# A change to a kernel

A Trainium2 kernel in raw Bass. Each change is traced through the code before it is run; then its result is given, and at the end why.

## The inputs

The reference program's inputs, by name, type and shape:

~~~text
x: float32 [64, 32, 256]
cond_2048: float32 [64, 256]
L0_cond_W_ih: float32 [256, 768]
L0_cond_W_hh: float32 [256, 768]
L0_cond_b_ih: float32 [768]
L0_cond_b_hh: float32 [768]
L0_attn_Wq: float32 [2048, 256]
L0_attn_Wk: float32 [2048, 256]
L0_attn_Wv: float32 [2048, 256]
L0_attn_Wo: float32 [256, 2048]
L0_attn_gq: float32 [128]
L0_attn_gk: float32 [128]
L0_cond2_b: float32 [256]
L0_ffn_w_gate: float32 [1024, 256]
L0_ffn_w_up: float32 [1024, 256]
L0_ffn_w_down: float32 [256, 1024]
L0_ffn_ln_weight: float32 [1024]
L1_cond_W_emb: float32 [256, 512]
L1_cond_b_emb: float32 [512]
L1_cond_g_norm: float32 [256]
L1_cond_W_qkv: float32 [256, 768]
L1_cond_g_q: float32 [16]
L1_cond_g_k: float32 [16]
L1_cond_W_out: float32 [256, 256]
L1_attn_gamma: float32 [256]
L1_attn_Wq: float32 [256, 2048]
L1_attn_Wkv: float32 [256, 256]
L1_attn_Wo: float32 [2048, 256]
L1_ffn_w_fc: float32 [1024, 256]
L1_ffn_w_proj: float32 [256, 1024]
~~~

## The kernel

This version passes the check below. Parts that the changes do not touch are left out, as marked.

~~~python
from contextlib import ExitStack
import numpy as np
import concourse.bass as bass
from concourse import mybir
F32 = mybir.dt.float32
BF16 = mybir.dt.bfloat16
I32 = mybir.dt.int32
ALU = mybir.AluOpType
ACT = mybir.ActivationFunctionType
AX = mybir.AxisListType
P = 128
B, T, D = 64, 32, 256
KD = D // P
H, HD = 16, 128
CD = 16
F = 1024
KF = F // P
GB = P // T
NA = 8
HALF = 2
BA = B // NA
TA = BA * T
GA = TA // P
# ... lines 24 to 51 left out
        self.sem, self.per_trip, self.n = sem, per_trip, 0
# ... lines 53 to 61 left out
def layers(nc, io, out):
    with ExitStack() as ctx:
# ... lines 64 to 82 left out
        w_big = sb("w_big", [P, 4, KD * H * HD])
        gru_mem = sb("gru_mem", [P, 2 * H * TA])
# ... lines 85 to 88 left out
        x1_late = w_big[:, 2, 3328:3840].rearrange("p (g n) -> p g n", g=GA)
        x2 = w_big[:, 2, 2048:2560].rearrange("p (g n) -> p g n", g=GA)
# ... lines 91 to 93 left out
        down_q = ffn_mem[:, 2 * F:3 * F].bitcast(BF16).rearrange("p (k n) -> p k n", k=KF)
        ln_row = ffn_mem[:, 3 * F:4 * F]
        fc_t = ffn_mem[:, 0:2 * F].rearrange("p (k n) -> p k n", k=KD)
        proj_t = ffn_mem[:, 2 * F:4 * F].rearrange("p (k n) -> p k n", k=KF)
# ... lines 98 to 102 left out
        psum = ctx.enter_context(nc.psum_tensor("psum", [P, 8, 512], F32))
        def bank(b):
            return psum[:, b, :]
# ... lines 106 to 113 left out
        def carve(area, n):
            o = carve_at[0]
            carve_at[0] += n
            return area[:, o:o + n]
# ... lines 118 to 132 left out
        w5_tmp = [area.rearrange("p (j n) -> p j n", j=GROUP) for area in
# ... lines 134 to 136 left out
        late = W5_PARTS[-1][0]
        rest = work[:, 0:RC]
        rest_abs = work[:, 12800:12800 + RC]
        rest_tmp = [w_big[:, 2, u * GROUP * RC:(u + 1) * GROUP * RC].rearrange("p (j n) -> p j n", j=GROUP) for u in range(2)]
# ... lines 141 to 144 left out
        def w5_piece(q):
            return gru_mem[:, (q - late) * PC:(q - late + 1) * PC] if q >= late else w5[:, q * PC:(q + 1) * PC]
# ... lines 147 to 160 left out
        head_ss = work[:, 9216:9216 + TA]
        p_rows = work[:, 9728:10240]
        att_t = work[:, 10240:10752].rearrange("p (e i) -> p e i", i=T)
        o_t = gru_mem[:, 0:H * TA].rearrange("p (h n) -> p h n", h=H)
# ... lines 165 to 174 left out
        def hidden_bufs(area):
            return (area[:, 0:1024], area[:, 1024:2048], area[:, 2048:2560].bitcast(BF16),
                    area[:, 2560:3072].bitcast(BF16).rearrange("p (f n) -> p f n", f=KF), area[:, 3072:4096])
        hid_of = [hidden_bufs(gru_mem[:, 4096:8192]), hidden_bufs(w_big[:, 3, :])]
        y_max, y_scale, gate_a, up_a = (stats[:, 320 + 4 * j:320 + 4 * j + GA] for j in range(4))
        h_ss, h_ms, h_r, h_max, h_rc, h_f, *h_as = (stats[:, 336 + j:337 + j] for j in range(6 + GA))
        w_all = w_big[:, :, :].rearrange("p w n -> p (w n)")
# ... lines 182 to 206 left out
        NC = GA * 2 * H
        c_ms, c_r, c_tmp = (stats[:, 8 + NC * j:8 + NC * (j + 1)] for j in range(3))
        c_max, c_sum, r_max, r_sum = (stats[:, 208 + 16 * j:224 + 16 * j] for j in range(4))
        l_bn = stats[:, 272:272 + 6 * GA].rearrange("p (g n) -> p g n", g=GA)
        l_mean, l_var, l_d, l_ms, l_r, l_b = (stats[:, 288 + GA * j:288 + GA * (j + 1)] for j in range(6))
        xl = work[:, 8704:9216].rearrange("p (g n) -> p g n", g=GA)
        xl_t = work[:, 9216:9728].rearrange("p (k n) -> p k n", k=KD)
        k_rot = work[:, 9728:10240].rearrange("p (s n) -> p s n", s=2)
        mask_bf = sb("mask_bf", [P, T], BF16)
        p1_t = work[:, 10496:11520].rearrange("p (g n) -> p g n", g=GA)
        r_att = work[:, 11520:12544].rearrange("p (g e j) -> p g e j", g=GA, j=T)
        q_cos = gru_mem[:, 0:4096].rearrange("p (h n) -> p h n", h=H)
        q_sin = gru_mem[:, 4096:8192].rearrange("p (h n) -> p h n", h=H)
        w5_back = [h_all.rearrange("p k b t -> p (k b t)")[:, n * 512:(n + 1) * 512] for n in range(7)] + [w_emb[:, 512:1024]]
        x3_buf = work[:, 12544:13056].rearrange("p (g n) -> p g n", g=GA)
# ... lines 222 to 228 stand in the diff
            (sem(n) for n in ("const_in", "gru_in", "steps_in", "emb_in", "raw_in", "w5_in", "wqk_in", "wv_in", "wo_in", "x_in",
                                      "x2_out", "v_in"))
        v_out = [sem(f"v_out{j}") for j in range(2)]
        v_sum, v_kept = tally("v_sum", 0), tally("v_kept", 0)
        const_on = tally("const_on", 0)
        raw_sum_on, raw_sum_all, prep_step = tally("raw_sum_on", 0), tally("raw_sum_all", 0), tally("prep_step", 0)
        ternary_on = tally("ternary_on", 0)
        shr_top = tally("shr_top", NG)
        shr_pre, shr_raised, shr_cut, rest_on, sq_on, w5_based, w5_on, shr_err, in_step, out_step = \
            (tally(n, k) for n, k in (("shr_pre", 1), ("shr_raised", NG), ("shr_cut", NG), ("rest_on", NG), ("sq_on", NG),
                                      ("w5_based", 1), ("w5_on", 1), ("shr_err", NG), ("in_step", 4), ("out_step", 10)))
        rest_based, rest_set, rest_sq, rest_sum, rest_done = \
            (tally(n, 0) for n in ("rest_based", "rest_set", "rest_sq", "rest_sum", "rest_done"))
        w5_turned, w5_kept = tally("w5_turned", 0), tally("w5_kept", 0)
        bias_in, hid_in, rows_in = sem("bias_in"), sem("hid_in"), sem("rows_in")
# ... lines 244 to 265 left out
        wa_in, wb_in, w_out_in, xc_in, xr_in, y_out = (sem(n) for n in ("wa_in", "wb_in", "w_out_in", "xc_in", "xr_in", "y_out"))
# ... lines 267 to 280 left out
                ("o1_on", BA), ("wo1_sum", GA), ("x3_on", GA)))
        x3_turned, xt2_on, conv2_on, fc_sum, relu_on, h2_on, res_on, pj_sum, y_on = \
            (tally(n, k) for n, k in (
                ("x3_turned", 1), ("xt2_on", 1), ("conv2_on", 2 * T), ("fc_sum", KF), ("relu_on", KF), ("h2_on", KF),
                ("res_on", 1), ("pj_sum", 1), ("y_on", 1)))
        c_step, r_step = tally("c_step", 26), tally("r_step", 11)
        block = ctx.enter_context(nc.Block())
        def x1_of(c):
            return x1 if c % 2 else x1_late
        def hid_bufs(c):
            return hid_of[isinstance(c, int) and c == NA - 1]
        def o1_of(c):
            return o1_first if isinstance(c, int) and c == 0 else o1_t
        def rows_of(c):
            return first_rows if isinstance(c, int) and c == 0 else x_c
# ... lines 296 to 302 stand in the diff
            return 2 if isinstance(c, int) and c == 0 else 4
        def cqk_bank(c, g):
            return 3 - g if isinstance(c, int) and c == 0 else 5
        def cv_out(c, g):
            return bank(2 if isinstance(c, int) and c == 0 else 4)[:, g * D:(g + 1) * D]
        def pj_out(c, g):
            return bank(6 + g)[:, 0:D] if isinstance(c, int) and c == NA - 1 else bank(6)[:, g * D:(g + 1) * D]
        def own_squares(c):
            return isinstance(c, int) and c >= NA - 2
        def co_bank(c):
            return 2 if isinstance(c, int) and c == 0 else 6
        def cw_bank(c):
            return 5 if isinstance(c, int) and c == 0 else 7
        def wo1_bank(g):
            return 3 if g else 5
# ... lines 318 to 323 left out
        def _(sp):
# ... lines 325 to 335 left out
            sp.dma_start(w_big[:, 2, :], io["Wv"]).then_inc(wv_in, 16)
            for j, src in enumerate(("Wq", "Wk")):
                sp.dma_start(w_big[:, j, :], io[src]).then_inc(wqk_in, 16)
            sp.dma_start(w_big[:, 3, :], io["Wo"]).then_inc(wo_in, 16)
# ... lines 340 to 345 left out
            def store_w5(n):
# ... lines 347 to 350 left out
                sp.dma_start(w5_dram[:, begin * PC:end * PC], gru_mem[:, 0:(end - begin) * PC] if begin == late else
# ... lines 352 to 355 left out
            with sp.Fori(0, 10) as pair:
                store_values(pair)
            store_w5(0)
            with sp.Fori(0, 4) as before:
# ... lines 360 to 378 left out
            def chunk(i, tail, ffn):
                if tail:
                    store_x2(i - 2)
                if ffn:
# ... lines 383 to 413 left out
            with sp.Fori(0, NA - 3) as last:
                chunk(last + 2, True, True)
            last_chunk(NA - 1)
            sp.wait_ge(x2_on.sem, GA * NA)
            sp.dma_start(out[:, GA * (NA - 1):GA * NA, :], x2).then_inc(y_out, 16)
            sp.wait_ge(y_out, 16)
# ... lines 420 to 426 left out
            def store(c):
                sp.wait_ge(y_on.sem, c + 1)
                sp.dma_start(out[:, bass.ds(c * GA, GA), :], y_buf).then_inc(y_out, 16)
# ... lines 430 to 432 left out
            with sp.Fori(0, NA - 4) as c:
# ... lines 434 to 441 left out
            for g in range(GA):
                sp.wait_ge(y_on.sem, NA + g)
                sp.dma_start(out[:, GA * (NA - 1) + g:GA * (NA - 1) + g + 1, :], y_buf[:, g:g + 1, :]).then_inc(y_out, 16)
            sp.wait_ge(y_out, (NA + 2) * 16)
        @block.tensor
        def _(pe):
# ... lines 448 to 466 left out
            def value_tile(pair, n, parts=range(KD)):
# ... lines 468 to 472 left out
                for k in parts:
                    for j in range(2):
                        mm = pe.matmul(bank(4 + n)[j * B:(j + 1) * B, :], h_all[:, k, :, 2 * pair + j],
                                       w_big[:, 2, k * H * HD + n * 512:k * H * HD + (n + 1) * 512],
# ... lines 477 to 508 left out
            def qk_tiles(i, u, tiles):
                for n in tiles:
# ... lines 511 to 513 left out
                    for o in range(HP):
                        at = (u * HU + pair * HP + o) * HD
                        for k in range(KD):
                            mm = pe.matmul(bank(n % 2)[:, o * TA:(o + 1) * TA],
                                           w_big[:, s, k * H * HD + at:k * H * HD + at + HD],
# ... lines 519 to 521 left out
            def square_sums(unit, pair):
# ... lines 523 to 525 left out
                for s in range(2):
                    for o in range(HP):
                        r = slice((2 * s + o) * T, (2 * s + o + 1) * T)
                        mm = pe.matmul(bank(2)[r, 0:TA], picks[:, PAIRS - 1 - pair:PAIRS - 1 - pair + T],
                                       sq[:, pair % 2 * 2 + s, o * TA:(o + 1) * TA],
                                       start=(pair == 0), stop=(pair == PAIRS - 1))
                mm.then_inc(pick_sum.sem, 1)
            def turn_squares(unit):
                pe.wait_ge(ss_kept.sem, unit + 1)
                for g in range(GA):
                    mm = pe.transpose(bank(2)[:, TA + g * P:TA + (g + 1) * P], head_ss[:, g * P:(g + 1) * P], ident[:])
# ... lines 537 to 570 left out
            def down_turn(c, g):
# ... lines 572 to 576 left out
                for f in range(KF):
                    mm = pe.transpose(bank_bf(6)[:, f * P:(f + 1) * P], hid_q[:, f * P:(f + 1) * P], ident_bf[:])
                mm.then_inc(hq_turned.sem, 1)
            def down(c, g):
# ... lines 581 to 585 left out
                for f in range(KF):
                    mm = pe.matmul(bank(7)[:, 0:D], hq_t[:, f, :], down_q[:, f, :], start=(f == 0), stop=(f == KF - 1))
                mm.then_inc(down_sum.sem, 1)
            def turn_x1(c):
                pe.wait_ge(x1_on.sem, GA * c + GA)
                for k in range(KD):
                    for g in range(GA):
                        mm = pe.transpose(bank(3)[:, k * TA + g * P:k * TA + (g + 1) * P],
# ... lines 594 to 602 left out
            def turn_yq(c):
                pe.wait_ge(yq_on.sem, c + 1)
                for k in range(KD):
                    for g in range(GA):
                        mm = pe.transpose(bank_bf(7)[:, k * TA + g * P:k * TA + (g + 1) * P],
                                          yq[:, g * D + k * P:g * D + (k + 1) * P], ident_bf[:])
                mm.then_inc(yq_turned.sem, 1)
            def residual(c, groups, heads=range(H)):
                for g in groups:
                    for h in heads:
                        mm = pe.matmul(wo_out(c, g), o_t[:, h, g * P:(g + 1) * P],
                                       w_big[:, 3, h * D:(h + 1) * D], start=(h == 0), stop=(h == H - 1))
                    if heads[-1] == H - 1:
                        mm.then_inc(wo_sum.sem, 1)
            def chunk(i):
                c = i - 1
                first, tail, ffn = i == 0, i >= 2, i >= 1
# ... lines 620 to 628 left out
                if ffn:
# ... lines 630 to 638 left out
                if ffn:
# ... lines 640 to 647 left out
                if ffn:
# ... lines 649 to 676 left out
                if ffn:
# ... lines 678 to 683 left out
                if ffn:
# ... lines 685 to 764 left out
            def turn_w5(tiles):
                for n in tiles:
# ... lines 767 to 814 left out
            def q_heads(c, heads):
                for h in heads:
                    if h == 2:
                        pe.wait_ge(v1_on.sem, c + 1)
                    elif h == 3:
                        pe.wait_ge(kr_on.sem, c + 1)
                    elif h >= 4:
                        pe.wait_ge(q_on.sem, H * c + h - 3)
                    for k in range(KD):
                        mm = pe.matmul(bank((h + 2) % 4)[:, 0:TA], wq1[:, k, h * HD:(h + 1) * HD], xl_t[:, k, :],
                                       start=(k == 0), stop=(k == KD - 1))
                    mm.then_inc(qh_sum.sem, 1)
# ... lines 827 to 835 left out
                                       k_rot[:, s, tok], q[:, :, tok], start=False, stop=(s == 1))
                mm.then_inc(sc_sum.sem, 1)
            def rot_outputs(c, g):
                pe.wait_ge(p1_on.sem, GA * c + g + 1)
                for b in range(GB):
                    n = g * GB + b
                    if n >= 4:
                        pe.wait_ge(o1_on.sem, BA * c + n - 3)
                    rows = slice(b * T, (b + 1) * T)
                    pe.matmul(bank((2 + n) % 4), v1[rows, g, :], p1_t[rows, g, :], start=True, stop=True)\
                        .then_inc(pv1_sum.sem, 1)
            def rot_project(c, g, heads):
                pe.wait_ge(o1_on.sem, BA * c + (BA if g else GB))
                for h in heads:
                    mm = pe.matmul(bank(wo1_bank(g))[:, 0:D], o1_of(c)[:, h, g * P:(g + 1) * P], wo1[:, h, :],
# ... lines 851 to 862 stand in the diff
                for k in range(KD):
                    for g in range(GA):
                        mm = pe.transpose(dst[:, k * TA + g * P:k * TA + (g + 1) * P], src[:, g, k * P:(k + 1) * P], ident[:])
                return mm
            def turn_x3(c):
                pe.wait_ge(x3_on.sem, GA * c + GA)
                channels_first(bank(7), ffn1(c)[0]).then_inc(x3_turned.sem, 1)
            def turn_rows(c):
                pe.wait_ge(xn_on.sem, c + 1)
                if not (isinstance(c, int) and c == 0):
                    pe.wait_ge(cz_on.sem, GA * c)
                channels_first(bank(row_bank(c)), xn).then_inc(xn_turned.sem, 1)
            def pj(c, groups):
                if 0 in groups:
                    pe.wait_ge(h2_on.sem, KF * c + KF)
                for g in groups:
                    for f in range(KF):
                        mm = pe.matmul(pj_out(c, g), h2_t[:, f, g * P:(g + 1) * P], proj_t[:, f, :],
                                       start=(f == 0), stop=(f == KF - 1))
                    if isinstance(c, int) and c == NA - 1:
                        mm.then_inc(pj_sum.sem, 1)
                if GA - 1 in groups and not (isinstance(c, int) and c == NA - 1):
                    mm.then_inc(pj_sum.sem, 1)
            def chunk1(i, cond, rot, ffn, prep, late):
                ci, ni = i + 1, i - 1
                begun = isinstance(i, int) and i == 0
                e = NA - 1
# ... lines 890 to 897 stand in the diff
                    pe.wait_ge(xnt_on.sem, ci + 1)
                    cond_qk(ci, 0)
                if ffn and rot:
                    turn_x3(ni)
                if rot:
                    pe.wait_ge(xlt_on.sem, i + 1)
                    for j in range(2):
                        for k in range(KD):
                            mm = pe.matmul(bank(1)[:, j * TA:(j + 1) * TA], w_kv[:, k, j * HD:(j + 1) * HD], xl_t[:, k, :],
                                           start=(k == 0), stop=(k == KD - 1))
                    mm.then_inc(kv_sum.sem, 1)
                if begun:
                    turn_y(e)
                if cond:
                    pe.wait_ge(cqkv_kept.sem, 3 * ci + 1)
                    cond_qk(ci, 1)
                if rot:
                    for g in range(GA):
                        for k in range(KD):
                            mm = pe.matmul(bank(0)[:, g * HD:(g + 1) * HD], xl_t[:, k, g * P:(g + 1) * P],
                                           w_kv[:, k, 2 * HD:3 * HD], start=(k == 0), stop=(k == KD - 1))
                    mm.then_inc(kv_sum.sem, 1)
                    q_heads(i, range(0, 2))
                if cond:
                    cond_v(ci)
                if begun:
                    q_heads(i, range(2, 4))
                    turn_yq(e)
                    q_heads(i, range(4, 6))
                    pe.wait_ge(yqt_on.sem, e + 1)
                    gate_up(e, 0)
                    q_heads(i, range(6, 9))
# ... lines 930 to 936 stand in the diff
                if begun:
                    gate_up(e, 2)
                    q_heads(i, range(10, 13))
                    gate_up(e, 3)
                    cond_scores(ci, 0)
                    cond_turn(ci, 1)
                    q_heads(i, range(13, H))
                    down_turn(e, 0)
                    rot_scores(i, 0)
                    rot_scores(i, 1)
                    down(e, 0)
                    cond_scores(ci, 1)
                    rot_outputs(i, 0)
                    down_turn(e, 1)
                    down(e, 1)
                    rot_outputs(i, 1)
                    rot_project(i, 0, range(0, 8))
                    pe.wait_ge(x2_on.sem, NA * GA)
                else:
                    if rot:
                        q_heads(i, range(10, 15))
                    if cond:
                        cond_scores(ci, 0)
                    if rot:
                        q_heads(i, (15,))
                    if cond:
                        cond_turn(ci, 1)
                    if rot:
# ... lines 965 to 968 left out
                    if late:
                        pj(ni - 1, (0,))
                    if rot:
                        rot_outputs(i, 0)
                    if late:
                        pj(ni - 1, (1,))
                    if rot:
                        rot_outputs(i, 1)
                        rot_project(i, 0, range(0, 8))
                if cond:
                    if late:
                        pe.wait_ge(y_on.sem, ni)
                    cond_outputs(ci, 0)
                if rot:
                    rot_project(i, 0, range(8, H))
                if cond:
                    cond_project(ci, 0)
                    if rot:
                        rot_project(i, 1, range(0, 5))
                    cond_outputs(ci, 1)
# ... lines 989 to 1000 stand in the diff
                    turn_w5(range(PIECES))
# ... lines 1002 to 1008 stand in the diff
            pe.wait_ge(wqk_in, 16 * 2)
            pe.wait_ge(h_kept.sem, T)
            pe.wait_ge(const_on.sem, 10)
            for n in range(QK_TILES):
                qk_tiles(0, 0, (n,))
                if n % 2 == 0 and n:
                    square_sums(0, n // 2 - 1)
            for n in range(0, 2):
                value_tile(T // 2 - 1, n)
            square_sums(0, 3)
            for n in range(2, V_TILES):
                value_tile(T // 2 - 1, n)
            pe.wait_ge(v_kept.sem, V_TILES * T // 2 - 2)
            pe.wait_ge(wo_in, 16)
            for i in range(NA - 1):
                chunk(i)
            last_chunk(NA - 1)
# ... lines 1026 to 1033 stand in the diff
        @block.scalar
        def _(act):
            for dst, src in ((w_hh, "W_hh"), (taps, "condT")):
                act.dma_start(dst, io[src]).then_inc(hid_in, 16)
            for dst, src in ((h_rows[:, 0, :], "cond_rows"), (ident[:], "ident")):
                act.dma_start(dst, io[src]).then_inc(rows_in, 16)
            act.wait_ge(const_on.sem, 7)
            act.activation(stats[:, 444:445], magic_col[:], ACT.Tanh)
            def keep_values(pair, half):
                for n in (2 * half, 2 * half + 1):
                    act.wait_ge(v_sum.sem, V_TILES * pair + n + 1)
                    if pair or half:
                        act.wait_ge(v_out[n % 2], 32 * (2 * pair + half))
                    act.activation(v_stage[:, n % 2, :], bank(4 + n), ACT.Copy).then_inc(v_kept.sem, 1)
            def absolute(q):
# ... lines 1049 to 1063 left out
            def from_top(n):
                upper = w5_tmp[n % NG][:, HALF:GROUP, :]
                act.wait_ge(shr_raised.sem, n + 1)
                act.activation(upper, upper, ACT.Relu, bias=top_col[:], scale=-1.0).then_inc(shr_top.sem, 1)
# ... lines 1068 to 1101 left out
            def keep_qk(unit, tiles):
                for n in tiles:
# ... lines 1104 to 1127 left out
            def keep_sums(unit):
                act.wait_ge(pick_sum.sem, unit * PAIRS + PAIRS)
                act.activation(head_ss, bank(2)[:, 0:TA], ACT.Identity, bias=head_eps[:]).then_inc(ss_kept.sem, 1)
            def keep_means(unit):
# ... lines 1132 to 1134 left out
                act.activation(qk_ms.rearrange("p (n h o) -> p n o h", n=2 * GA, o=HP),
                               bank(2)[:, TA:2 * TA].rearrange("p (n o x) -> p n o x", n=2 * GA, o=HP)[:, :, :, 0:PAIRS],
# ... lines 1137 to 1160 left out
            def keep_outputs(unit, u, tiles):
                for n in tiles:
# ... lines 1163 to 1190 left out
            def keep_yq(c):
                act.wait_ge(yq_turned.sem, c + 1)
                act.activation(yq_t.rearrange("p k n -> p (k n)"), bank_bf(7)[:, 0:KD * TA], ACT.Copy)\
                    .then_inc(yqt_on.sem, 1)
            def chunk(i):
                c = i - 1
                first, tail, ffn = i == 0, i >= 2, i >= 1
# ... lines 1198 to 1207 left out
                elif ffn:
# ... lines 1209 to 1223 left out
                if ffn:
# ... lines 1225 to 1248 left out
                if ffn:
# ... lines 1250 to 1256 left out
                if ffn:
                    keep_yq(c)
            def last_chunk(i):
# ... lines 1260 to 1282 left out
                row_squares(0)
# ... lines 1284 to 1314 left out
                row_squares(1)
# ... lines 1316 to 1321 left out
            def keep_w5(tiles):
                for n in tiles:
                    act.wait_ge(w5_turned.sem, n + 1)
                    src = bank(n % 2).rearrange("p (j n) -> p j n", j=4)
                    if n < 4:
                        dst = fc_t[:, :, 2 * n * P:(2 * n + 2) * P].rearrange("p k (o n) -> p o k n", o=2)
# ... lines 1328 to 1332 left out
            def row_squares(c):
                act.wait_ge(xc_in, 16 * c + 16)
                for g in range(GA):
                    if not (isinstance(c, int) and c == 0 and g == 0):
                        act.wait_ge(xs_on.sem, GA * c + g)
                    act.activation(square_junk, rows_of(c)[:, g, :], ACT.Square, scale=float(D ** -0.5),
                                   accum_out=x_ms[:, g:g + 1]).then_inc(xs_on.sem, 1)
# ... lines 1340 to 1394 left out
                    act.wait_ge(wo1_sum.sem, GA * c)
                for n in range(g * GB, (g + 1) * GB):
                    act.wait_ge(pv1_sum.sem, BA * c + n + 1)
                    act.activation(o1_of(c)[:, :, n * T:(n + 1) * T], bank((2 + n) % 4).rearrange("p (h i) -> p h i", h=H),
                                   ACT.Copy).then_inc(o1_on.sem, 1)
            def keep_x3(c):
                act.wait_ge(x3_turned.sem, c + 1)
                act.activation(ffn1(c)[1].rearrange("p k n -> p (k n)"), bank(7), ACT.Copy).then_inc(xt2_on.sem, 1)
            def keep_residual(c):
                act.wait_ge(y_out, 16 * c + 16)
                act.activation(y_buf.rearrange("p g n -> p (g n)"), x3_buf.rearrange("p g n -> p (g n)"),
                               ACT.Copy).then_inc(res_on.sem, 1)
            def relus(c, tiles):
                for f in tiles:
# ... lines 1409 to 1415 stand in the diff
            def chunk1(i, cond, rot, ffn, prep, late):
                ci, ni = i + 1, i - 1
                begun = isinstance(i, int) and i == 0
                e = NA - 1
                if rot:
                    act.wait_ge(xl_turned.sem, i + 1)
                    for k in range(KD):
                        ins = act.activation(xl_t[:, k, :], bank(0)[:, k * TA:(k + 1) * TA], ACT.Copy,
                                             scale=cols[:, GM0 + k:GM0 + k + 1])
                    ins.then_inc(xlt_on.sem, 1)
                if cond:
                    keep_cond_qk(ci, 0, 1)
                if ffn and rot:
                    keep_x3(ni)
                if begun:
                    keep_y(e)
                if cond:
                    keep_cond_qk(ci, 1, 2)
                if rot:
                    act.wait_ge(kv_sum.sem, 2 * i + 2)
# ... lines 1436 to 1441 stand in the diff
                    silu(e, 1)
                    hidden_squares(e, 0)
                if cond:
                    keep_cond_turned(ci, 0)
                if begun:
                    silu(e, 2)
                    silu(e, 3)
                    hidden_squares(e, 1)
                if cond:
                    keep_cond_turned(ci, 1)
                if begun:
                    keep_hidden(e, 0)
                if rot:
                    rot_exps(i, 0)
                    rot_exps(i, 1)
                if begun:
                    keep_hidden(e, 1)
                if cond:
                    cond_exps(ci, 0)
                if rot:
                    keep_rot_outputs(i, 0)
                if cond:
                    spread_cond_probs(ci, 0)
                if rot:
                    keep_rot_outputs(i, 1)
                if cond:
# ... lines 1468 to 1490 stand in the diff
                    keep_residual(ni)
            keep_qk(0, range(0, 2))
            squares(GROUPS - 2)
            keep_qk(0, range(2, 4))
            squares(GROUPS - 1)
            keep_qk(0, range(4, QK_TILES))
            act.wait_ge(raw_in, 16 * 3)
            sum_raw(0)
            keep_values(T // 2 - 1, 0)
            act.wait_ge(shr_err.sem, GROUPS)
            keep_sums(0)
            sum_raw(1)
            keep_values(T // 2 - 1, 1)
            sum_raw(2)
            for i in range(NA - 1):
                chunk(i)
# ... lines 1507 to 1514 stand in the diff
        @block.gpsimd
        def _(pool):
            const_on.raised_by(pool.memset(ones[:], 1.0))
            const_on.raised_by(pool.memset(minus_half[:], -0.5))
            const_on.raised_by(pool.memset(magic_col[:], MAGIC))
            const_on.raised_by(pool.memset(top_col[:], MAGIC + QMAX))
            const_on.raised_by(pool.memset(less_col[:], -float(QMAX)))
            const_on.raised_by(pool.memset(rms_eps[:], 1e-6))
            const_on.raised_by(pool.memset(head_eps[:], 1e-5))
            const_on.raised_by(pool.memset(picks[:], 0.0))
            pool.wait_ge(const_on.sem, 8)
            const_on.raised_by(pool.memset(picks[:, PAIRS - 1:PAIRS], 1.0 / HD))
            def times_base(q):
                pool.wait_ge(in_step.sem, in_step.at(q + 1, 0))
# ... lines 1529 to 1536 left out
            for q in range(3, PIECES):
                times_scale(q - 3)
                if q >= late:
                    pool.wait_ge(hid_sum.sem, (q - late + 1) * PC // B + 1)
# ... lines 1541 to 1554 left out
            def chunk(i, tail, ffn):
# ... lines 1556 to 1565 left out
                for g in range(GA):
                    pool.wait_ge(cqkv_kept.sem, 3 * c + g + 1)
                    pool.tensor_tensor(c_sq[:, g, :], c_qk[:, g, :], c_qk[:, g, :], ALU.mult).then_inc(csq_on.sem, 1)
            def norm_rms(c):
                pool.wait_ge(lv_on.sem, c + 1)
                pool.tensor_tensor(l_r, l_ms, minus_half[:, 0:GA], ALU.pow).then_inc(lr_on.sem, 1)
                pool.wait_ge(lr_on.sem, c + 1)
                pool.tensor_tensor(l_b, l_mean, l_r, ALU.mult).then_inc(lb_on.sem, 1)
            def relu_squares(c, tiles):
                for f in (() if own_squares(c) else tiles):
                    pool.wait_ge(relu_on.sem, KF * c + f + 1)
                    pool.tensor_tensor(h2_t[:, f, :], relu[:, f % 2, :], relu[:, f % 2, :], ALU.mult).then_inc(h2_on.sem, 1)
            def chunk1(i, cond, rot, ffn, prep, late):
                if cond:
                    cond_squares(i + 1)
# ... lines 1581 to 1596 stand in the diff
            times_scale(PIECES - 1)
            chunk(0, False, False)
            chunk(1, False, True)
            pool.wait_ge(rest_set.sem, NG + 1)
            rest_done.raised_by(pool.tensor_tensor(blocks(rest), blocks(rest), per_block(rest_scale), ALU.mult))
            with pool.Fori(0, NA - 3) as last:
                chunk(last + 2, True, True)
            head_rms(UNITS - 2)
            hidden_rms(NA - 3, 0)
            hidden_rms(NA - 3, 1)
            row_rms(0)
            cond_squares(0)
            pool.wait_ge(pv_sum.sem, UNITS * PAIRS)
            pads_on.raised_by(pool.memset(c_v, 0.0))
            hidden_rms(NA - 2, 0)
            hidden_rms(NA - 2, 1)
            row_rms(1)
# ... lines 1614 to 1621 stand in the diff
        @block.vector
        def _(dve):
            def link(ins, step=prep_step, trip=0, fill=None):
                step.raised_by(ins)
                if fill is not None:
                    next(fill, None)
                dve.wait_ge(step.sem, step.at(trip, step.n))
            def conv(c, lags, x, y, in_on, halves, conv_on, bias):
                for lag in lags:
                    for k in range(KD):
                        tap = taps[:, k, B - 1 - lag:B - lag]
                        src = x[:, k, :].rearrange("p (b t) -> p b t", t=T)
                        dst = y[:, k, :].rearrange("p (b t) -> p b t", t=T)
                        if lag == 0:
                            if k < halves:
# ... lines 1637 to 1910 left out
            def chunk(i):
                c = i - 1
                first, tail, ffn = i == 0, i >= 2, i >= 1
# ... lines 1914 to 1917 left out
                def conv1(lags):
                    if ffn:
                        conv(c, lags, x_t, y_t, xt_on, 1, conv_on, cols[:, B0:B0 + KD])
# ... lines 1921 to 1937 left out
                if ffn:
# ... lines 1939 to 1958 left out
                if ffn:
                    quantise_y(c, flink)
                    ffn_step.end_trip()
            def last_chunk(i):
# ... lines 1963 to 1972 left out
                def conv1(lags):
                    conv(c, lags, x_t, y_t, xt_on, 1, conv_on, cols[:, B0:B0 + KD])
# ... lines 1975 to 2029 left out
            def conv_last(lags):
                conv(NA - 1, lags, x_t, y_t, xt_on, 1, conv_on, cols[:, B0:B0 + KD])
# ... lines 2032 to 2035 left out
            def film_rows(c, clink):
# ... lines 2037 to 2039 left out
                for j, op in ((0, ALU.mult), (1, ALU.add)):
                    for k in range(KD):
                        src = bank(row_bank(c))[:, k * TA:(k + 1) * TA] if j == 0 else xn_t[:, k, :]
# ... lines 2043 to 2081 left out
            def turn_k(c, rlink):
                dve.wait_ge(kv_sum.sem, 2 * c + 1)
                for j, tabs in enumerate(((cos_k, sin_k2), (sin_k, cos_k2))):
                    for s in range(2):
                        ins = dve.tensor_tensor(by_sequence((k_rot, k_tmp)[j][:, s, :]),
                                                by_sequence(bank(1)[:, j * TA:(j + 1) * TA]),
# ... lines 2088 to 2091 left out
            def turn_q(c, heads):
                for h in heads:
                    dve.wait_ge(qh_sum.sem, H * c + h + 1)
                    src = by_sequence(bank((h + 2) % 4)[:, 0:TA])
# ... lines 2096 to 2110 left out
                rlink(dve.tensor_reduce(r_sum, att1, AX.X, ALU.add))
                rlink(dve.reciprocal(r_sum, r_sum))
                rlink(dve.tensor_tensor(att1, att1, per_row(r_sum, T), ALU.mult))
                dve.transpose(p1_t[:, g, :], att1.rearrange("p e j -> p (e j)")).then_inc(p1_on.sem, 1)
            def add_attention1(c):
                dve.wait_ge(xr_in, 16 * c + 16)
                for g in range(GA):
                    dve.wait_ge(wo1_sum.sem, GA * c + g + 1)
                    dve.tensor_tensor(ffn1(c)[0][:, g, :], bank(wo1_bank(g))[:, 0:D], x_r[:, g, :], ALU.add)\
                        .then_inc(x3_on.sem, 1)
            def chunk1(i, cond, rot, ffn, prep, late):
                ci, ni = i + 1, i - 1
                def clink(ins):
                    link(ins, c_step, ci)
                def rlink(ins):
# ... lines 2126 to 2131 stand in the diff
                e = NA - 1
                def elink(ins):
                    link(ins, hid_step, e)
                def turn_heads(n):
                    for _ in range(2 * n):
                        next(heads, None)
                conv2(range(0, 3))
                if rot:
                    turn_k(i, rlink)
                if begun:
                    quantise_y(e, lambda ins: link(ins, ffn_step, e))
                    ffn_step.end_trip()
                if rot:
                    turn_heads(1)
                if cond:
# ... lines 2147 to 2150 left out
                if begun:
# ... lines 2152 to 2154 left out
                conv2(range(3, 4))
                if begun:
# ... lines 2157 to 2159 left out
                if begun:
# ... lines 2161 to 2163 left out
                conv2(range(4, 7))
                if rot:
# ... lines 2166 to 2168 left out
                if begun:
# ... lines 2170 to 2174 left out
                if rot:
                    rot_soft_out(i, 1, rlink)
                if cond:
                    cond_soft_out(ci, 0, clink)
                if begun:
                    add_ffn(e, 1)
                if rot and not cond:
                    conv2(range(7, T))
                if late:
                    dve.wait_ge(res_on.sem, ni)
                    dve.wait_ge(pj_sum.sem, ni)
                    dve.tensor_tensor(y_buf.rearrange("p g n -> p (g n)"), bank(6),
                                      y_buf.rearrange("p g n -> p (g n)"), ALU.add).then_inc(y_on.sem, 1)
                if cond:
                    cond_soft_in(ci, 1, clink)
                if cond:
                    conv2(range(7, 10))
# ... lines 2192 to 2203 stand in the diff
                if ffn and not cond:
                    dve.wait_ge(y_out, 16 * ni + 16)
                    if rot:
                        dve.wait_ge(pj_sum.sem, ni + 1)
                        dve.tensor_tensor(y_buf.rearrange("p g n -> p (g n)"), bank(6),
                                          ffn1(ni)[0].rearrange("p g n -> p (g n)"), ALU.add).then_inc(y_on.sem, 1)
                    else:
                        for g in range(GA):
                            dve.wait_ge(pj_sum.sem, ni + g + 1)
                            dve.tensor_tensor(y_buf[:, g, :], pj_out(ni, g), ffn1(ni)[0][:, g, :],
                                              ALU.add).then_inc(y_on.sem, 1)
                if rot and cond:
                    if ffn:
                        dve.wait_ge(res_on.sem, ni + 1)
                    add_attention1(i)
                if rot:
                    r_step.end_trip()
            for part in range(2, 5):
                piece_out(PIECES - 2, part)
            errors(GROUPS - 2)
            errors(GROUPS - 1)
            for part in range(5):
                piece_out(PIECES - 1, part)
            rest_group(0)
            rest_group(1)
            for i in range(NA - 1):
                chunk(i)
# ... lines 2231 to 2238 stand in the diff
def trig_tables():
    inv = (1.0 / np.float32(10000.0) ** (np.arange(0, HD, 2, dtype=np.float32) / np.float32(HD))).astype(np.float32)
    angle = np.concatenate([inv, inv])[:, None] * np.arange(T, dtype=np.float32)[None, :]
    cos, sin = np.cos(angle).astype(np.float32), np.sin(angle).astype(np.float32)
    sign = np.where(np.arange(HD) < HD // 2, -1.0, 1.0).astype(np.float32)[:, None]
    scale = np.float32(HD ** -0.5)
    mask = np.where(np.arange(T)[None, :] > (np.arange(P) % T)[:, None], np.float32(NEG), np.float32(0))
    return np.ascontiguousarray(np.stack(
        [mask, cos, sin, cos * scale, sin * sign * scale, -cos * sign * scale, sin * scale], 1).astype(np.float32))
def host_layouts(inp):
    a = {k: np.asarray(v) for k, v in inp.items()}
    x, cond = a["x"], a["cond_2048"]
    def rows(w):
        return np.ascontiguousarray(w.reshape(-1, P, w.shape[1]).transpose(1, 0, 2))
    def flat(w):
# ... lines 2254 to 2308 left out
~~~

## The check

Each version is built for the chip and then run in the instruction-level simulator with its race detector on. The run must end, and the outputs must be finite and agree with the reference within bounds. A version can fail by a data race, a semaphore race, a deadlock, NaN or inf, wrong values, a read of memory that it has not written, or a refusal by the build. The simulator fills memory that was never written with NaN and refuses most reads of bytes that still belong to an earlier tile.

## Change 1, to the kernel above

~~~diff
--- before.py
+++ after.py
@@ -222,7 +222,7 @@
         h2_t = h_all[:, 0].rearrange("p b t -> p (b t)").rearrange("p (f n) -> p f n", f=KF)
         states = h_all[:, 1].rearrange("p b t -> p (b t)")
         x3_t = states[:, 0:512].rearrange("p (k n) -> p k n", k=KD)
-        y3_t = states[:, 512:1024].rearrange("p (k n) -> p k n", k=KD)
+        y3_homes = [area.rearrange("p (k n) -> p k n", k=KD) for area in (states[:, 512:1024], w_big[:, 2, 2048:2560])]
         relu = states[:, 1024:1536].rearrange("p (u n) -> p u n", u=2)
         k_tmp = states[:, 1536:2048].rearrange("p (s n) -> p s n", s=2)
         const_in, gru_in, steps_in, emb_in, raw_in, w5_in, wqk_in, wv_in, wo_in, x_in, x2_out, v_in = \
@@ -296,7 +296,9 @@
         def ffn1(c):
             if isinstance(c, int) and c == NA - 1:
                 return x_c, *(work[:, j * 512:(j + 1) * 512].rearrange("p (k n) -> p k n", k=KD) for j in range(2))
-            return x3_buf, x3_t, y3_t
+            return x3_buf, x3_t, y3_homes[c % 2]
+        def fc_out(c, f):
+            return bank(f % 2)[:, 0:TA] if c >= NA - 2 else bank(6 + f % 2)[:, 0:TA]
         def wo_out(c, g):
             return bank(g)[:, 0:D] if isinstance(c, int) and c == NA - 1 else bank(3)[:, g * D:(g + 1) * D]
         def row_bank(c):
@@ -851,12 +853,16 @@
                                    start=(h == 0), stop=(h == H - 1), skip_group_check=True)
                 if heads[-1] == H - 1:
                     mm.then_inc(wo1_sum.sem, 1)
-            def fc(c):
-                for f in range(KF):
+            def fc(c, tiles=range(KF)):
+                if 0 in tiles:
+                    pe.wait_ge(conv2_on.sem, 2 * T * c + 2 * T)
+                    if c < NA - 2:
+                        pe.wait_ge(xt2_on.sem, c + 2)
+                for f in tiles:
                     if f >= 2:
                         pe.wait_ge(relu_on.sem, KF * c + f - 1)
                     for k in range(KD):
-                        mm = pe.matmul(bank(f % 2)[:, 0:TA], fc_t[:, k, f * P:(f + 1) * P], ffn1(c)[2][:, k, :],
+                        mm = pe.matmul(fc_out(c, f), fc_t[:, k, f * P:(f + 1) * P], ffn1(c)[2][:, k, :],
                                        start=(k == 0), stop=(k == KD - 1))
                     mm.then_inc(fc_sum.sem, 1)
             def channels_first(dst, src):
@@ -890,8 +896,6 @@
                 if isinstance(i, int) and i == 1:
                     pe.wait_ge(w5_kept.sem, PIECES)
                 if rot:
-                    if late:
-                        pe.wait_ge(relu_on.sem, KF * ni)
                     pe.wait_ge(xl_on.sem, i + 1)
                     channels_first(bank(0), xl).then_inc(xl_turned.sem, 1)
                 if cond:
@@ -930,7 +934,10 @@
                     gate_up(e, 1)
                     q_heads(i, range(9, 10))
                 elif rot:
-                    q_heads(i, range(2, 10))
+                    for h in range(2, 10, 2):
+                        q_heads(i, range(h, h + 2))
+                        if late:
+                            fc(ni - 1, range(h - 2, h))
                 if cond:
                     pe.wait_ge(cqkv_kept.sem, 3 * ci + 3)
                     cond_turn(ci, 0)
@@ -989,12 +996,13 @@
                     if rot:
                         rot_project(i, 1, range(5, 10))
                     cond_project(ci, 1)
+                    if rot and not begun:
+                        rot_project(i, 1, range(10, 13))
                 elif rot:
                     rot_project(i, 1, range(H))
                 if rot and not cond:
                     turn_x3(i)
-                if ffn:
-                    pe.wait_ge(conv2_on.sem, 2 * T * ni + 2 * T)
+                if ffn and ni >= NA - 2:
                     fc(ni)
                 if begun:
                     pe.wait_ge(w5_again, 16 * PIECES)
@@ -1002,7 +1010,7 @@
                 if prep:
                     turn_rows(i + 2)
                 if rot and cond:
-                    rot_project(i, 1, range(10, H))
+                    rot_project(i, 1, range(10 if begun else 13, H))
                 if ffn and not cond:
                     pe.wait_ge(y_on.sem, ni)
                     pj(ni, range(GA))
@@ -1026,8 +1034,8 @@
             pe.wait_ge(wb_in, 16 * 2)
             chunk1(0, True, True, False, True, False)
             chunk1(1, True, True, True, True, False)
-            with pe.Fori(0, NA - 4) as last:
-                chunk1(last + 2, True, True, True, True, True)
+            for i in range(2, NA - 2):
+                chunk1(i, True, True, True, True, True)
             chunk1(NA - 2, True, True, True, False, True)
             chunk1(NA - 1, False, True, True, False, True)
             chunk1(NA, False, False, True, False, False)
@@ -1409,7 +1417,7 @@
                     act.wait_ge(fc_sum.sem, KF * c + f + 1)
                     if f >= 2:
                         act.wait_ge(h2_on.sem, KF * c + f - 1)
-                    act.activation(relu[:, f % 2, :], bank(f % 2)[:, 0:TA], ACT.Relu).then_inc(relu_on.sem, 1)
+                    act.activation(relu[:, f % 2, :], fc_out(c, f), ACT.Relu).then_inc(relu_on.sem, 1)
                     if own_squares(c):
                         act.wait_ge(relu_on.sem, KF * c + f + 1)
                         act.activation(h2_t[:, f, :], relu[:, f % 2, :], ACT.Square).then_inc(h2_on.sem, 1)
@@ -1436,6 +1444,8 @@
                     act.activation(v1[:].rearrange("p g n -> p (g n)"), bank(0)[:, 0:GA * HD], ACT.Copy).then_inc(v1_on.sem, 1)
                 if cond:
                     keep_cond_v(ci)
+                if late:
+                    relus(ni - 1, range(KF))
                 if begun:
                     keep_yq(e)
                     silu(e, 0)
@@ -1468,23 +1478,21 @@
                     cond_exps(ci, 1)
                     keep_cond_outputs(ci, 0)
                     spread_cond_probs(ci, 1)
+                if prep and not begun:
+                    row_squares(i + 2)
+                if cond:
                     keep_cond_outputs(ci, 1)
                 if rot and not cond:
                     keep_x3(i)
-                if ffn:
-                    relus(ni, range(0, 2))
-                if prep:
+                if ffn and ni >= NA - 2:
+                    relus(ni, range(KF))
+                if begun:
                     row_squares(i + 2)
-                if begun:
                     keep_w5(range(0, 4))
-                if ffn:
-                    relus(ni, range(2, 4))
                 if prep:
                     scale_rows(i + 2)
                 if begun:
                     keep_w5(range(4, PIECES))
-                if ffn:
-                    relus(ni, range(4, KF))
                 if cond:
                     apply_norm(ci)
                 if ffn and cond:
@@ -1507,8 +1515,8 @@
             last_chunk(NA - 1)
             chunk1(0, True, True, False, True, False)
             chunk1(1, True, True, True, True, False)
-            with act.Fori(0, NA - 4) as last:
-                chunk1(last + 2, True, True, True, True, True)
+            for i in range(2, NA - 2):
+                chunk1(i, True, True, True, True, True)
             chunk1(NA - 2, True, True, True, False, True)
             chunk1(NA - 1, False, True, True, False, True)
             chunk1(NA, False, False, True, False, False)
@@ -1581,16 +1589,12 @@
                 if isinstance(i, int) and i == 0:
                     hidden_rms(NA - 1, 0)
                     hidden_rms(NA - 1, 1)
-                if ffn:
-                    relu_squares(i - 1, range(0, 2))
+                if late:
+                    relu_squares(i - 2, range(KF))
                 if prep:
                     row_rms(i + 2)
-                if ffn:
-                    relu_squares(i - 1, range(2, 4))
                 if cond:
                     norm_rms(i + 1)
-                if ffn:
-                    relu_squares(i - 1, range(4, KF))
             pool.wait_ge(rest_on.sem, GROUPS)
             pool.wait_ge(h_on.sem, T)
             pool.memset(probs_t[:], 0.0).then_inc(pads_on.sem, 1)
@@ -1614,8 +1618,8 @@
             norm_rms(0)
             chunk1(0, True, True, False, True, False)
             chunk1(1, True, True, True, True, False)
-            with pool.Fori(0, NA - 4) as last:
-                chunk1(last + 2, True, True, True, True, True)
+            for i in range(2, NA - 2):
+                chunk1(i, True, True, True, True, True)
             chunk1(NA - 2, True, True, True, False, True)
             chunk1(NA - 1, False, True, True, False, True)
             chunk1(NA, False, False, True, False, False)
@@ -2126,6 +2130,10 @@
                     link(ins, r_step, i)
                 def conv2(lags):
                     if ffn and rot:
+                        if 0 in lags and ni == 1:
+                            dve.wait_ge(y_out, 16)
+                        if 0 in lags and ni >= 2:
+                            dve.wait_ge(fc_sum.sem, KF * (ni - 1))
                         conv(ni, lags, *ffn1(ni)[1:], xt2_on, 1, conv2_on, None)
                 heads = turn_q(i, range(H)) if rot else iter(())
                 begun = isinstance(i, int) and i == 0
@@ -2192,12 +2200,16 @@
                 if cond:
                     cond_soft_out(ci, 1, clink)
                 if cond:
-                    conv2(range(10, T))
+                    conv2(range(10, 20))
                 if cond:
                     layer_norm(ci, clink)
                     c_step.end_trip()
+                if cond:
+                    conv2(range(20, 26))
                 if prep:
                     film_rows(i + 2, lambda ins: link(ins, c_step, i + 2))
+                if cond:
+                    conv2(range(26, T))
                 if rot and not cond:
                     add_attention1(i)
                     conv(i, range(T), *ffn1(i)[1:], xt2_on, 1, conv2_on, None)
@@ -2231,8 +2243,8 @@
             last_chunk(NA - 1)
             chunk1(0, True, True, False, True, False)
             chunk1(1, True, True, True, True, False)
-            with dve.Fori(0, NA - 4) as last:
-                chunk1(last + 2, True, True, True, True, True)
+            for i in range(2, NA - 2):
+                chunk1(i, True, True, True, True, True)
             chunk1(NA - 2, True, True, True, False, True)
             chunk1(NA - 1, False, True, True, False, True)
             chunk1(NA, False, False, True, False, False)
~~~

### Trace

1. The hunks in order.
- `y3_t` becomes `y3_homes`. Even c keeps `states[:, 512:1024]`; odd c takes `w_big[:, 2, 2048:2560]`, the bytes of `x2`.
- `ffn1` picks `y3_homes[c % 2]`. New `fc_out` gives banks 0/1 for c >= 6, else banks 6/7.
- `fc` takes tiles and waits on `conv2_on`, plus `xt2_on` for c < 6.
- PE drops its `relu_on` wait, threads `fc(ni - 1)` through heads 2 to 9, keeps a late `fc(ni)` only for ni >= 6, and moves projection heads 10 to 12 earlier.
- ACT moves `relus` after `keep_cond_v`, and `row_squares` ahead of `keep_cond_outputs(ci, 1)`.
- Pool takes `relu_squares(i - 2)` before `row_rms`.
- DVE adds waits on `y_out` and `fc_sum` before lag 0, and splits lags 10 to 31 around `layer_norm` and `film_rows`.
- The four Fori loops of chunks 2 to 5 become Python loops.

2. Is every FFN chunk done once? `late` holds for i = 2..7, giving `fc(0)`..`fc(5)`. At i = 7, ni = 6 runs `fc(6)` at the end; at i = 8, ni = 7 runs `fc(7)`. ACT's `relus` follows the same indices. Pool runs `relu_squares(0..5)`, and `own_squares` covers 6 and 7 on ACT. Counts agree: `fc_sum`, `relu_on` and `h2_on` each gain 8 per chunk, in order.

3. Unrolling. With i = 2..5, the int tests compare c with 0 or NA-1. For i = 5, `row_squares(7)` and `film_rows(7)` see an int 7, but `rows_of` and `row_bank` special-case only 0. `r_step.end_trip()` and `c_step.end_trip()` are called in each body, as chunks 0, 1 and 6 already do in Python. The modulus `c % 2` and `c >= NA - 2` now always receive ints, as does `relus`. SP keeps its own Fori, but the printed store does not call `ffn1`.

4. Does odd y3 overwrite `x2` before its store? The last `x2` write is in chunk1(0). SP issues the store from `x2` with `.then_inc(y_out, 16)` and then `sp.wait_ge(y_out, 16)` before any later store. DVE waits `y_out` 16 when ni == 1, i = 2, before lag 0. The full 16 means the data has moved, so the DMA read is over; no other DMA can fill that count early. Whether another second-layer name sits on those 512 columns is in lines left out.

5. Reuse of a y3 home. At i = 3, ni = 2 returns to the even home, last read by `fc(0)` in chunk 2. The wait is `fc_sum` >= 8*(2-1) = 8, all of `fc(0)`. At i = 5, ni = 4: 24, all of `fc(2)`. At i = 7, ni = 6: 40, which is `fc(4)`, finished in chunk 6. For ni = 0 there is no earlier reader of the kind, and PE's `w5_kept` wait at i == 1 precedes `turn_x3(0)`.

6. Does `x3_t` lose its protection? Formerly PE saw `conv2_on` for c before turning x3 of c+1. Now the wait in `fc(ni - 1)` comes after `turn_x3(ni)`. In chunk 2, `keep_x3(1)` overwrites `x3_t`, read by conv of c = 0 in DVE chunk 1. `turn_x3(1)` waits `x3_on` >= 4, raised by `add_attention1(1)`, which DVE issues after `conv2(range(26, T))`. The Trainium skill calls the VectorE queue strict FIFO and says the next op waits for the pipe to empty unless it is not held. The later op's completion therefore comes after the convs' reads, and the printed code leans on the same kind of last-instruction increment in `turn_k`. It holds, with less margin than before.

7. Does `fc` read finished y3? `fc(0)` waits `conv2_on` 64 = 2*32*0+64; `fc(5)` waits 384. KD*T = 64 increments come per chunk. The last lags 26 to 31 now end DVE's previous chunk, and nothing they need comes from the `fc` in question.

8. Bank 7 against `fc`. `turn_x3(ni)` writes bank 7 early in the chunk and ACT copies it, raising `xt2_on` to ni+1 = c+2. `pe.wait_ge(xt2_on.sem, c + 2)` is exactly that; c = 5 needs 7, from `keep_x3(6)` in chunk 7. The earlier bank 7 user, `cond_project`, feeds the layer norm whose `xl_on` PE awaited at chunk start.

9. Bank 6 against `fc`. Previous writers are `pj(ni - 2)` and `cond_outputs(ci - 1, ·)`. DVE's read of the former ends with `y_on`, awaited before `cond_outputs(ci - 1, 0)`. ACT's read of the latter feeds `cond_project`, hence `xl_on`. Inside the chunk, `fc` tile f >= 2 waits `relu_on` 8c+f-1, so the tile f-2 read is over. `pj(ni - 1, (0,))` then waits `h2_on` 8c+8, after all relu reads. Collisions count by bank and quadrant, and PE in bank 6 with ACT in bank 7 differ in bank. The banks of `cond_turn`, `cond_scores` and `rot_scores` are in omitted lines; `cond_turn` waits on `cqkv_kept`, which fits banks 4/5 but does not prove it.

10. The dropped wait on `relu_on` before `channels_first(bank(0), xl)`. In chunks 2 to 7 no middle `fc` now touches bank 0. Its last user is `rot_outputs`, n = 6, and `rot_project(c, 1, ...)` awaited all eight `o1_on`. `fc(6)` uses banks 0/1 after that same wait, and `fc(7)` follows `pj(6)`, which waited `h2_on` 56.

11. `relu` and `h2_t`. ACT's f = 0 for c follows `fc_sum` for c; PE issued that after `pj(c - 1)`, which had waited for all of the squares of c-1 and reads `h2_t` before the new write. At c = 6, `fc(6)` also follows `pj(5)`.

12. Can the interleave lock? ACT reaches `relus` after `keep_cond_v`; PE issued `cond_v` before head 2. Head 9 needs `q_on` for six heads from DVE. Could DVE be held by `keep_cond_turned`, now after `relus`? `cond_turn(ci, 0)` already followed head 9 on PE, so DVE could not have needed it first. Pool's `cond_squares` needs only `cqkv_kept`, raised earlier, then serves `h2_on`.

13. `row_squares(i + 2)` now precedes `keep_cond_outputs(ci, 1)`. It waits `xc_in`. If SP's load of `x_c` waited on the condition attention of ci, a cycle would close through `keep_cond_outputs(ci, 1)`. SP's loop lines are left out. A store wait on `y_on` is harmless: it needs `pj`, whose relus come earlier on ACT. The printed residual uses `x_r`, not `x_c`. `x_ms` was consumed before `scale_rows` of the prior row, presumably by wait. `square_junk` placement is unseen.

14. Projection heads 10 to 12 stay in bank 3, order 0..15 preserved, with `range(13, H)` finishing and incrementing; chunk 0 keeps `range(10, H)`. The lag ranges 10-20, 20-26, 26-32 leave no gap.

15. Forecast. No printed line breaks. The remaining doubts are unseen aliases of `w_big[:, 2, 2048:2560]`, the hidden cond banks, and the early `xc_in` wait. The riskiest new access is the odd y3 write over `x2`, closed by `dve.wait_ge(y_out, 16)` and later `dve.wait_ge(fc_sum.sem, KF * (ni - 1))`. A pass is expected.

Verdict before the run: it passes the check (chance of passing: 73 in 100).

### Result

The version passed the check. It also gave the right result on a Trainium2 chip.

## Why change 1 passed

A near version failed with a data race:

~~~text
PsumBankConflict: PSUM bank conflict (core 0): Activation READ(psum) and the earlier PE WRITE(psum) both use PSUM bank 6, partitions 0-31, and nothing orders them: the earlier instruction is PE instruction #3141 and engine Activation is only synchronized with PE instructions through #3139.
Prior Instruction I-4400 :  PE Matmult out=[dt.float32@psum_set+3328:[[4096, 128], [1, 256]]] in=[dt.float32@h_all_set+2816:[[4096, 128], [1, 256]], dt.float32@ffn_mem_set+1152:[[4096, 128], [1, 128]]] start_tensor_calc=False stop_tensor_calc=True tile_size=(128, 128) tile_position=(0, 0)  update:S[fc_sum]++1
[cut]
~~~

From that version to this one:

~~~diff
--- before.py
+++ after.py
@@ -299,5 +299,5 @@
             return x3_buf, x3_t, y3_homes[c % 2]
         def fc_out(c, f):
-            return bank(f % 2)[:, 0:TA] if c >= NA - 2 else bank(6)[:, f % 2 * TA:(f % 2 + 1) * TA]
+            return bank(f % 2)[:, 0:TA] if c >= NA - 2 else bank(6 + f % 2)[:, 0:TA]
         def wo_out(c, g):
             return bank(g)[:, 0:D] if isinstance(c, int) and c == NA - 1 else bank(3)[:, g * D:(g + 1) * D]
@@ -857,4 +857,6 @@
                 if 0 in tiles:
                     pe.wait_ge(conv2_on.sem, 2 * T * c + 2 * T)
+                    if c < NA - 2:
+                        pe.wait_ge(xt2_on.sem, c + 2)
                 for f in tiles:
                     if f >= 2:
~~~

The easiest place to break is where PE fills one `fc` tile while Activation drains the tile before it. PE waits only `if f >= 2:`, on `relu_on` at `KF * c + f - 1`, which covers reads through tile f-2. So the write of tile f and the read of tile f-1 are unordered by design. The Trainium skill's PSUM page states the deciding rule: a write and a read by two engines in one bank and quadrant collide even at disjoint columns. They therefore need separate banks.

`bank(6 + f % 2)[:, 0:TA]` gives them that; the kernel before the change alternated `bank(f % 2)`. The near version put both tiles in halves of `bank(6)`. Its message names the PE write at offset 3328 = 6·512 + 256, the second half of bank 6. Weight offset 1152 = 1024 + 128 makes it tile 1, k = 1. Activation was synchronized only through #3139; its READ is likely the `ACT.Relu` of tile 0.

The move brings in bank 7, which `turn_x3` fills and `keep_x3` reads. `pe.wait_ge(xt2_on.sem, c + 2)` orders that read before `fc`. The new banks without this wait: not run.

The trace in hindsight. The forecast was right. Step 9 decided it: it counted the `relu_on` wait as covering tile f-2 and separated PE from Activation by bank; step 8 closed bank 7. One false phrase: step 7's "now end DVE's previous chunk"; `add_attention1(i)` still follows `conv2(range(26, T))`, as step 6 says. Step 3's account of the int tests is also too narrow: `own_squares` tests `c >= NA - 2`, which no printed call in chunks 2 to 5 reaches. Step 15's riskiest access was the write over `x2`; the near version broke for want of the bank split instead. Steps 4, 9 and 13 rested partly on left-out lines, and "presumably by wait" in step 13 was a guess. For this build, the pass settles the open doubts about aliases of `w_big[:, 2, 2048:2560]`, the hidden banks and the early `xc_in` wait; the chip run gave the right result.

To carry over. When a matmul's output tiles move to other PSUM banks, check that each pair of tiles the waits let overlap lies in different banks, and that the new bank's earlier reader is awaited.
